# A change to a kernel

A Trainium2 kernel in Tile for eight cores. Each change is traced through the code before it is run; then its result is given, and at the end why.

## The inputs

From the reference program:

~~~python
kernel_name = 'mk_adaln_d1_jaxref_r8_604416'
~~~

The reference program's inputs, by name, type and shape, before any split over the cores:

~~~text
L0_attn_x: bfloat16 [32, 256, 128]
L0_attn_w_qkv: bfloat16 [384, 128]
L0_attn_b_qkv: bfloat16 [384]
L0_attn_w1_write: bfloat16 [64, 128]
L0_attn_w2_write: bfloat16 [64, 128]
L0_attn_w1_read: bfloat16 [64, 128]
L0_attn_w2_read: bfloat16 [64, 128]
L0_attn_w_out: bfloat16 [128, 128]
L0_attn_b_out: bfloat16 [128]
L0_attn_decay_logits: bfloat16 [16]
L0_attn_bias_scale: bfloat16 [16]
L0_ffn_Wg: bfloat16 [128, 8]
L0_ffn_W1: bfloat16 [8, 128, 256]
L0_ffn_W2: bfloat16 [8, 128, 256]
L0_ffn_W3: bfloat16 [8, 256, 128]
L0_c: bfloat16 [32, 128]
L0_wmod: bfloat16 [128, 768]
~~~

## The kernel

This version passes the check below.

~~~python
from concourse import mybir
import concourse.bass as bass
A = mybir.AluOpType
AF = mybir.ActivationFunctionType
AX = mybir.AxisListType
F = mybir.dt.float32
BF = mybir.dt.bfloat16
HF = mybir.dt.float16
SH = ("core_a", "core_b", "hbm")
def input_shard_spec():
    return {"L0_attn_x": (SH, None, None), "L0_c": (SH, None)}
def bcast(ap, axis, n):
    ap = ap.unsqueeze(axis)
    shape = list(ap.shape)
    shape[axis] = n
    return ap.to_broadcast(shape)
def kernel(tc, ins, outs):
    nc = tc.nc
    V, S, G, T = nc.vector, nc.scalar, nc.gpsimd, nc.tensor
    NB = 4
    x_d = ins["L0_attn_x"]
    out_v = outs[0].rearrange("(r b) (p n) d -> b p r (n d)", r=8, n=2)
    from contextlib import ExitStack
    with ExitStack() as es:
        cp = es.enter_context(tc.sbuf_pool(name="const", bufs=1))
        wk = es.enter_context(tc.sbuf_pool(name="work", bufs=2))
        big = es.enter_context(tc.sbuf_pool(name="big", bufs=3))
        dr = es.enter_context(tc.tile_pool(name="dram", bufs=1, space=bass.MemoryType.DRAM))
        ET = mybir.EngineType
        ms = es.enter_context(ExitStack())
        ms.enter_context(tc.manual_schedule(engines={ET.PE, ET.Activation, ET.DVE, ET.Pool, ET.SP}))
        x = cp.tile([128, NB, 2, 128], BF, name="x")
        def load_x(eng, b0, b1):
            eng.dma_start(out=x[:, b0:b1].rearrange("p b n d -> p b (n d)"), in_=x_d[b0:b1].rearrange("b (p n) d -> p b (n d)", n=2))
        c_sb = cp.tile([4, 128], BF, name="c_sb")
        wmod = cp.tile([128, 768], BF, name="wmod")
        wraw = cp.tile([128, 5, 128], BF, name="wraw")
        load_x(nc.sync, 0, 1)
        S.dma_start(out=c_sb[:], in_=ins["L0_c"][:, :])
        S.dma_start(out=wmod[:], in_=ins["L0_wmod"][:, :])
        S.preload_act_table_set("natural_log_exp_and_others")
        G.dma_start(out=wraw[:, 0:3, :], in_=ins["L0_attn_w_qkv"].rearrange("(s p) d -> p s d", p=128))
        for i, nm in enumerate(["w1_read", "w2_read", "w1_write", "w2_write"]):
            nc.sync.dma_start(out=wraw[64 * (i % 2):64 * (i % 2) + 64, 3 + i // 2, :], in_=ins["L0_attn_" + nm][:, :])
        bq = cp.tile([128, 384], BF, name="bq")
        V.memset(bq[:], 0.0)
        nc.sync.dma_start(out=bq[0:1, :], in_=ins["L0_attn_b_qkv"][:].unsqueeze(0))
        dl = cp.tile([128, 2, 16], BF, name="dl")
        nc.sync.dma_start(out=dl[:, 0, :], in_=ins["L0_attn_decay_logits"][:].partition_broadcast(128))
        nc.sync.dma_start(out=dl[:, 1, :], in_=ins["L0_attn_bias_scale"][:].partition_broadcast(128))
        load_x(nc.sync, 1, 4)
        ident = cp.tile([128, 128], BF, name="ident")
        G.memset(ident[:].bitcast(F), 0.0)
        G.affine_select(ident[:], ident[:], pattern=[[1, 128]], compare_op=A.not_equal, fill=1.0, base=0, channel_multiplier=-1)
        epst = cp.tile([128, 1], F, name="epst")
        V.memset(epst[:], 1e-5)
        row0 = cp.tile([128, 128], HF, name="row0")
        V.memset(row0[:], 0.0)
        V.memset(row0[0:1, :], 1.0)
        hT = [cp.tile([128, 257], HF, name=f"hT{b}") for b in range(NB)]
        for b in range(NB):
            V.memset(hT[b][:, 0:1], 0.0)
        identh = cp.tile([128, 128], HF, name="identh")
        x1 = [cp.tile([128, 2, 128], F, name=f"x1_{b}") for b in range(NB)]
        h2T = [cp.tile([128, 256], HF, name=f"h2T{b}") for b in range(NB)]
        hw = [cp.tile([128, 8, 256], BF, name=f"hw{b}") for b in range(NB)]
        ys = [cp.tile([128, 256], BF, name=f"ys{b}") for b in range(NB)]
        ev = [cp.tile([128, 8, 256], BF, name=f"ev{b}") for b in range(NB)]
        gab = cp.tile([128, NB, 2, 128], F, name="gab")
        wo = cp.tile([128, NB, 128], HF, name="wo")
        woT = cp.tile([128, 128], BF, name="woT")
        mod = cp.tile([128, 6, 4], F, name="mod")
        wqkvT = cp.tile([128, 384], BF, name="wqkvT")
        wl = cp.tile([128, 2, 2, 6, 16], BF, name="wl")
        fac = cp.tile([128, 2, 2, 16], F, name="fac")
        wmf = cp.tile([128, 2, 128], F, name="wmf")
        scT = cp.tile([128, 4], F, name="scT")
        scb = cp.tile([128, 4], BF, name="scb")
        with tc.psum_pool(name="psU", bufs=1) as pu, tc.psum_pool(name="psA", bufs=1) as ps:
            def mt(shape, dt, name, tag="p"):
                return ps.tile(shape, dt, name=name, tag=tag, bufs={"p": 2, "z": 1}[tag])
            def stats(src, mv, n):
                st = wk.tile([128, n, 6], F, name="st", bufs=3)
                for i in range(n):
                    V.bn_stats(st[:, i, :], src[:, i, :])
                for i in range(n):
                    V.bn_aggr(mv[:, i, :], st[:, i, :])
            xn = [cp.tile([128, 2, 128], HF, name=f"xn{b}") for b in range(NB)]
            mv1 = cp.tile([128, NB, 2, 2], F, name="mv1")
            rs1 = cp.tile([128, NB, 2], F, name="rs1")
            nm1 = cp.tile([128, NB, 2], F, name="nm1")
            def norm1(b0, b1, E):
                for b in range(b0, b1):
                    stats(x[:, b], mv1[:, b], 2)
                rs, nm = rs1[:, b0:b1].rearrange("p b n -> p (b n)"), nm1[:, b0:b1].rearrange("p b n -> p (b n)")
                mv = mv1[:, b0:b1].rearrange("p b n s -> p (b n) s")
                S.activation(rs, mv[:, :, 1], AF.Ln, bias=epst[:])
                S.activation(rs, rs, AF.Exp, scale=-0.5)
                yield
                V.scalar_tensor_tensor(nm, mv[:, :, 0], -1.0, rs, op0=A.mult, op1=A.mult)
                for b in range(b0, b1):
                    for n in range(2):
                        E.tensor_scalar(xn[b][:, n, :], x[:, b, n, :], rs1[:, b, n:n + 1], nm1[:, b, n:n + 1], op0=A.mult, op1=A.add)
                yield
            ctp = mt([128, 4], BF, "ctp")
            T.transpose(ctp[:], c_sb[:], ident[0:4, 0:4])
            ce = cp.tile([128, 4], F, name="ce")
            S.activation(ce[:], ctp[:], AF.Exp, scale=-1.0)
            n0 = norm1(0, 1, V)
            next(n0)
            V.tensor_scalar_add(ce[:], ce[:], 1.0)
            V.reciprocal(ce[:], ce[:])
            V.tensor_tensor(scb[:], ctp[:], ce[:], op=A.mult)
            V.tensor_tensor(scT[:], ctp[:], ce[:], op=A.mult)
            next(n0)
            mp = mt([128, 6, 4], F, "mp", "z")
            for j in (0, 1, 3, 4):
                T.matmul(mp[:, j, :], lhsT=wmod[:, j * 128:(j + 1) * 128], rhs=scb[:], start=True, stop=True)
            tl = mt([128, 2, 128], BF, "tl")
            for i in range(2):
                T.transpose(tl[:, i, :], wraw[:, 3 + i, :], ident[:])
            mpv = mp[:].rearrange("p (a j) b -> p a j b", a=2)
            mov = mod[:].rearrange("p (a j) b -> p a j b", a=2)
            V.tensor_copy(mov[:, :, 0, :], mpv[:, :, 0, :])
            V.tensor_scalar_add(mov[:, :, 1, :], mpv[:, :, 1, :], 1.0)
            for rw in range(2):
                src = tl[:, rw, :].rearrange("p (w h c) -> p w c h", w=2, c=4)
                for w in range(2):
                    (S.copy if rw else V.tensor_copy)(wl[:, rw, w, 0:4, :], src[:, w])
                    (S.copy if rw else V.tensor_copy)(wl[:, rw, w, 4:6, :], src[:, w, 1:3, :])
            def w_qkv():
                tp = mt([128, 3, 128], BF, "tp", "z")
                for i in range(3):
                    T.transpose(tp[:, i, :], wraw[:, i, :], ident[:])
                S.mul(wqkvT[:, 0:128], tp[:, 0, :], 8 ** -0.5)
                S.copy(wqkvT[:, 128:384], tp[:, 1:3, :].rearrange("p a b -> p (a b)"))
            qtok = [cp.tile([128, 2, 2112], BF, name=f"qtok{i}") for i in range(2)]
            ktok = [cp.tile([128, 2, 8, 128], BF, name=f"ktok{i}") for i in range(2)]
            K2 = [cp.tile([128, 8, 128], BF, name=f"K2_{i}") for i in range(2)]
            vtok = [cp.tile([128, 2, 16, 9], HF, name=f"vtok{b}") for b in range(NB)]
            msk = cp.tile([128, 2, 64], BF, name="msk")
            pos = cp.tile([128, 2], F, name="pos")
            G.iota(pos[:], pattern=[[128, 2]], base=-128, channel_multiplier=1, allow_small_or_imprecise_dtypes=True)
            def zero_tok(i):
                for kb in range(2):
                    G.memset(qtok[i][:, kb, 0:2048].rearrange("p (h x) -> p h x", x=128)[:, :, 0:64].bitcast(F), 0.0)
                    G.memset(ktok[i][:, kb, :, 0:64].bitcast(F), 0.0)
            def mask_tok(i):
                for kb in range(2):
                    V.tensor_copy(qtok[i][:, kb, 0:2048].rearrange("p (h x) -> p h x", x=128)[:, :, 64:128], bcast(msk[:, 0], 1, 16))
                    V.tensor_copy(ktok[i][:, kb, :, 64:128], bcast(msk[:, 1], 1, 8))
            zero_tok(0)
            G.memset(msk[:], 0.0)
            G.memset(msk[:, 1, 0:31], 1.0)
            G.affine_select(msk[:, 0, 0:31], msk[:, 0, 0:31], pattern=[[-4, 31]], compare_op=A.is_ge, fill=-1e36, base=-4, channel_multiplier=1)
            G.affine_select(msk[:, 1, 0:31], msk[:, 1, 0:31], pattern=[[-4, 31]], compare_op=A.is_ge, fill=0.0, base=-4, channel_multiplier=1)
            for j in range(4):
                G.affine_select(msk[:, 0, 31:63], msk[:, 0, 31:63], pattern=[[-4, 32]], compare_op=A.not_equal, fill=2.0 ** (-34 * (j - 2)), base=-j, channel_multiplier=1)
                G.affine_select(msk[:, 1, 31:63], msk[:, 1, 31:63], pattern=[[-4, 32]], compare_op=A.not_equal, fill=-2.0 ** (17 + 34 * (j - 2)), base=-j, channel_multiplier=1)
            for b in range(NB):
                G.memset(vtok[b][:, :, :, 8:9], 1.0)
            bout = cp.tile([1, 128], BF, name="bout")
            wg = cp.tile([128, 8], BF, name="wg")
            w1 = cp.tile([128, 8, 256], BF, name="w1")
            w2 = cp.tile([128, 8, 256], BF, name="w2")
            w3 = cp.tile([128, 8, 2, 128], BF, name="w3")
            gbo = cp.tile([128, NB, 128], HF, name="gbo")
            tieb = cp.tile([128, 8], F, name="tieb")
            mhalf = cp.tile([128, 2], F, name="mhalf")
            euler = cp.tile([128, 2], F, name="euler")
            lnd = cp.tile([128, 16], F, name="lnd")
            arg = cp.tile([128, 2, 2, 16], F, name="arg")
            def decay():
                S.activation(lnd[:], dl[:, 0, :], AF.Exp, scale=-1.0)
                S.activation(lnd[:], lnd[:], AF.Ln, bias=1.0)
                yield
                for kb in range(2):
                    V.tensor_scalar(arg[:, kb, 0, :], lnd[:], pos[:, kb:kb + 1], -1.0, op0=A.mult, op1=A.mult)
                    V.tensor_scalar(arg[:, kb, 1, :], lnd[:], pos[:, kb:kb + 1], None, op0=A.mult)
                S.activation(fac[:], arg[:], AF.Exp)
                yield
                V.tensor_tensor(fac[:, :, 0, :], fac[:, :, 0, :], bcast(dl[:, 1, :], 1, 2), op=A.mult)
                yield
            def late_setup():
                nc.sync.dma_start_transpose(woT[:].unsqueeze(1), ins["L0_attn_w_out"][:, :])
                nc.sync.dma_start(out=bout[:], in_=ins["L0_attn_b_out"][:].unsqueeze(0))
                nc.sync.dma_start(out=wg[:], in_=ins["L0_ffn_Wg"][:, :])
                for i in range(2):
                    G.memset(K2[i][64:128].rearrange("p i x -> p (i x)").bitcast(F), 0.0)
                V.tensor_copy(identh[:], ident[:])
                G.memset(mhalf[:], -0.5)
                G.memset(euler[:], 2.718281828459045)
                G.iota(tieb[:], pattern=[[1, 8]], base=0, channel_multiplier=0, allow_small_or_imprecise_dtypes=True)
                G.tensor_scalar(tieb[:], tieb[:], -1e-6, 0.0, op0=A.mult, op1=A.add)
                G.memset(gbo[:].bitcast(F), 0.0)
                S.copy(wmf[:], wmod[:].rearrange("p (a j d) -> p a j d", a=2, j=3)[:, :, 2])
                yield
                gp = mt([4, 2, 128], F, "gp", "z")
                for i in range(2):
                    T.matmul(gp[:, i, :], lhsT=scT[:], rhs=wmf[:, i], start=True, stop=True)
                yield
                gm = cp.tile([4, 2, 128], F, name="gm")
                gs = cp.tile([4, 2, 128], F, name="gs")
                gv = cp.tile([4, 2, 128], F, name="gv")
                V.tensor_scalar(gs[:], gp[:], 0.0, 2.0, op0=A.is_ge, op1=A.mult)
                V.tensor_copy(gv[:], gp[:])
                V.scalar_tensor_tensor(gm[:], gv[:], -1.0, gv[:], op0=A.mult, op1=A.max)
                V.tensor_scalar_max(gm[:], gm[:], 0.25)
                V.scalar_tensor_tensor(gm[:], gs[:], -1.0, gm[:], op0=A.add, op1=A.mult)
                gd = dr.tile([4, 256], F, name="gd")
                nc.sync.dma_start(out=gd[:], in_=gm[:].rearrange("b a d -> b (a d)"))
                nc.sync.dma_start(out=gab[:].rearrange("p b a d -> p (b a d)"), in_=gd[:].rearrange("b x -> (b x)").partition_broadcast(128))
                yield
                yield
                yield
                G.tensor_tensor(gbo[0:1], gab[0:1, :, 0, :], bcast(bout[:], 1, NB), op=A.mult)
                G.tensor_tensor(wo[:], gab[:, :, 0, :], bcast(woT[:], 1, NB), op=A.mult)
                nc.sync.dma_start(out=w1[:], in_=ins["L0_ffn_W1"].rearrange("e d h -> d e h"))
                nc.sync.dma_start(out=w2[:], in_=ins["L0_ffn_W2"].rearrange("e d h -> d e h"))
                nc.sync.dma_start(out=w3[:].rearrange("p e k d -> p (e k) d"), in_=ins["L0_ffn_W3"].rearrange("e (k p) d -> p (e k) d", p=128))
                yield
            res = {}
            def q_(v, o):
                return v[..., o:o + 8]
            def phase_p(b):
                E = V if b == 0 else G
                xp = mt([128, 256], F, "xp")
                xpv = xp[:].rearrange("p (q n) -> p n q", n=2)
                for n in range(2):
                    T.matmul(xpv[:, n, :], lhsT=xn[b][:, n, :], rhs=ident[:], start=True, stop=True)
                if b == 0:
                    w_qkv()
                yield
                V.tensor_scalar(hT[b][:, 1:257], xp[:], mod[:, 1, b:b + 1], mod[:, 0, b:b + 1], op0=A.mult, op1=A.add)
                if b == 0:
                    V.tensor_scalar_mul(bq[0:1, 0:128], bq[0:1, 0:128], 8 ** -0.5)
                yield
                q, k, v = qtok[b % 2], ktok[b % 2], vtok[b]
                P = wk.tile([128, 2, 6, 2, 2, 16], BF, name="P")
                qkv = wk.tile([128, 2, 384], F, name="qkv")
                qv = q[:].rearrange("p k (w y) -> p k w y", w=2)[:, :, :, 0:1024].rearrange("p k w (i x) -> p k w i x", x=128)
                kv = k[:, :, :, 0:64].rearrange("p k i (w x) -> p k w i x", w=2)
                q5 = qkv[:, :, 0:128].rearrange("p k (w i e) -> p k w i e", w=2, e=8)
                k5 = qkv[:, :, 128:256].rearrange("p k (w i e) -> p k w i e", w=2, e=8)
                def split(kb):
                    for r in range(2):
                        G.tensor_copy(q_(qv[:, kb], 8 * r), q5[:, kb])
                        G.tensor_copy(q_(kv[:, kb], 16 * r), k5[:, kb])
                    G.tensor_tensor(q_(qv[:, kb], 16), q5[:, kb], q_(qv[:, kb], 0), op=A.subtract)
                    G.tensor_tensor(q_(kv[:, kb], 8), k5[:, kb], q_(kv[:, kb], 0), op=A.subtract)
                for kb in range(2):
                    cur = hT[b][:, 1 + 128 * kb:129 + 128 * kb]
                    prv = hT[b][:, 128 * kb:128 + 128 * kb]
                    pb = mt([128, 2, 6, 2, 16], F, "pb")
                    pbv = pb[:].rearrange("p w c r h -> p (w c) r h")
                    T.matmul(pbv[:, :, 0, :], lhsT=cur, rhs=wl[:, 0].rearrange("p w c h -> p (w c h)"), start=True, stop=True)
                    T.matmul(pbv[:, 6:12, 1, :], lhsT=cur, rhs=wl[:, 1, 1].rearrange("p c h -> p (c h)"), start=True, stop=True)
                    T.matmul(pbv[:, 0:6, 1, :], lhsT=prv, rhs=wl[:, 1, 0].rearrange("p c h -> p (c h)"), start=True, stop=True)
                    S.copy(P[:].rearrange("p w c k r h -> p (w c) k (r h)")[:, :, kb, :], pbv.rearrange("p w r h -> p w (r h)"))
                    pa = mt([128, 384], F, "pa")
                    T.matmul(pa[:], lhsT=cur, rhs=wqkvT[:], start=True, stop=False)
                    T.matmul(pa[:], lhsT=row0[:], rhs=bq[:], start=False, stop=True)
                    if kb == 0:
                        V.tensor_copy(qkv[:, kb, :], pa[:])
                    else:
                        S.copy(qkv[:, kb, :], pa[:])
                    yield
                    if kb == 0 and b > 0:
                        split(0)
                p1 = P[:, 0].rearrange("p c k r h -> p c (k r h)")
                p2 = P[:, 1].rearrange("p c k r h -> p c (k r h)")
                L = wk.tile([128, 6, 64], BF, name="L")
                Y = wk.tile([128, 6, 64], BF, name="Y")
                G.tensor_tensor(Y[:, 0:3], p1[:, 1:4], bcast(p2[:, 0], 1, 3), op=A.mult)
                E.tensor_tensor(Y[:, 3:6], p1[:, 3:6], p2[:, 2:5], op=A.mult)
                V.tensor_tensor(L[:, 0:3], bcast(p1[:, 0], 1, 3), p2[:, 1:4], op=A.mult)
                V.tensor_tensor(L[:, 3:6], p1[:, 2:5], p2[:, 3:6], op=A.mult)
                if b > 0:
                    V.tensor_copy(v[:, :, :, 0:8], qkv[:, :, 256:384].rearrange("p k (h e) -> p k h e", e=8))
                    yield
                V.tensor_tensor(L[:], L[:], Y[:], op=A.subtract)
                E.tensor_tensor(Y[:], L[:], L[:], op=A.mult)
                if b == 0:
                    split(0)
                split(1)
                qk = wk.tile([128, 2, 16, 8], F, name="qk")
                qf = qkv[:, :, 0:128].rearrange("p k (h e) -> p k h e", e=8)
                kf = qkv[:, :, 128:256].rearrange("p k (h e) -> p k h e", e=8)
                if b > 0:
                    V.tensor_tensor(qk[:], qf, kf, op=A.mult)
                    yield
                ss = wk.tile([128, 64], F, name="ss")
                V.tensor_reduce(ss[:], Y[:].rearrange("p c m -> p m c"), axis=AX.X, op=A.add)
                V.tensor_scalar_max(ss[:], ss[:], 1e-24)
                S.activation(ss[:], ss[:], AF.Ln)
                S.activation(ss[:], ss[:], AF.Exp, scale=-0.5)
                if b == 0:
                    V.tensor_tensor(qk[:], qf, kf, op=A.mult)
                pd = wk.tile([128, 32], F, name="pd")
                V.tensor_reduce(pd[:], qk[:].rearrange("p k h e -> p (k h) e"), axis=AX.X, op=A.add)
                S.activation(pd[:], pd[:], AF.Exp)
                yield
                g = wk.tile([128, 2, 2, 16], F, name="g")
                V.tensor_tensor(g[:].rearrange("p k r h -> p (k r h)"), ss[:], fac[:].rearrange("p k r h -> p (k r h)"), op=A.mult)
                Lv = L[:].rearrange("p c (k r w i) -> p k r w i c", k=2, r=2, w=2)
                gv_ = g[:].rearrange("p k r (w i) -> p k r w i", w=2)
                Q = wk.tile([128, 2, 16, 128], BF, name="Q", bufs=3)
                K = wk.tile([128, 2, 8, 128], BF, name="K", bufs=3)
                for kb in range(2):
                    V.tensor_tensor(kv[:, kb, :, :, 24:27], Lv[:, kb, 1, :, :, 3:6], bcast(gv_[:, kb, 1], 3, 3), op=A.mult)
                    V.tensor_tensor(kv[:, kb, :, :, 27:30], Lv[:, kb, 1, :, :, 0:3], bcast(gv_[:, kb, 1], 3, 3), op=A.mult)
                    V.tensor_tensor(qv[:, kb, :, :, 24:30], Lv[:, kb, 0], bcast(gv_[:, kb, 0], 3, 6), op=A.mult)
                    nc.sync.dma_start_transpose(K[:, kb], k[:, kb].rearrange("p i x -> p (i x)"))
                    if kb == 0:
                        nc.sync.dma_start_transpose(Q[:, 0, 0:8], q[:, 0, 0:1024])
                        nc.sync.dma_start_transpose(Q[:, 0, 8:16], q[:, 0, 1024:2048])
                        nc.sync.dma_start(out=K2[b % 2][0:64], in_=K[0:64, 0])
                    else:
                        nc.sync.dma_start_transpose(Q[:, 1], q[:, 1, 0:2048])
                if b == 0:
                    V.tensor_copy(v[:, :, :, 0:8], qkv[:, :, 256:384].rearrange("p k (h e) -> p k h e", e=8))
                vd = wk.tile([128, 32, 9], BF, name="vd")
                G.tensor_tensor(vd[:], v[:].rearrange("p k h e -> p (k h) e"), bcast(pd[:], 2, 9), op=A.mult)
                res[b] = (Q, K, vd)
                yield
            TY = ((0, 0), (0, 1), (1, 1))
            su, pt = {}, {}
            def a_su(s):
                b, ty, h0 = s // 6, s % 6 // 2, 8 * (s % 2)
                Q, K, vd = res[b]
                kb, qb = TY[ty]
                ks = K2[b % 2] if ty == 1 else K[:, kb]
                u = su[s] = pu.tile([128, 8, 128], F, name="su", offset=4096 * (s % 2))
                for m in range(8):
                    T.matmul(u[:, m, :], lhsT=ks[:, m, :], rhs=Q[:, qb, h0 + m, :], start=m % 4 == 0, stop=m % 4 == 3, skip_group_check=True)
            def a_exp(s):
                p = pt[s] = big.tile([128, 8, 128], BF, name="pt", bufs=4)
                S.activation(p[:].rearrange("p m q -> p (m q)"), su.pop(s)[:].rearrange("p m q -> p (m q)"), AF.Exp)
            def a_pv(s):
                b, ty, h0 = s // 6, s % 6 // 2, 8 * (s % 2)
                kb, qb = TY[ty]
                if s % 6 == 0:
                    vd = res[b][2]
                    op = res[b, "op"] = ps.tile([128, 2, 16, 9], F, name="op", tag="op", bufs=1)
                    T.matmul(op[:].rearrange("p k h e -> p (k h e)"), lhsT=ident[:], rhs=vd[:].rearrange("p m e -> p (m e)"), start=True, stop=False, skip_group_check=True)
                op, p = res[b, "op"], pt.pop(s)
                for m in range(8):
                    T.matmul(op[:, qb, h0 + m, :], lhsT=p[:, m, :], rhs=vtok[b][:, kb, h0 + m, :], start=False, stop=s % 6 == 5 and m == 7, skip_group_check=True)
            def phase_z(b):
                op = res[b, "op"]
                om = op[:].rearrange("p k h e -> p (k h) e")
                rc = wk.tile([128, 32], F, name="rc")
                V.reciprocal(rc[:], om[:, :, 8])
                o = wk.tile([128, 2, 128], HF, name="o")
                V.tensor_tensor(o[:].rearrange("p k (h e) -> p (k h) e", e=8), om[:, :, 0:8], bcast(rc[:], 2, 8), op=A.mult)
                yield
                to = mt([128, 2, 128], HF, "to", "z")
                for kb in range(2):
                    T.transpose(to[:, kb, :], o[:, kb, :], identh[:])
                oT = wk.tile([128, 256], HF, name="oT")
                V.tensor_copy(oT[:], to[:].rearrange("p k t -> p (k t)"))
                yield
                wp = mt([128, 2, 128], F, "wp", "z")
                for n in range(2):
                    T.matmul(wp[:, n, :], lhsT=row0[:], rhs=gbo[:, b, :], start=True, stop=False)
                    T.matmul(wp[:, n, :], lhsT=oT[:].rearrange("p (q n) -> p n q", n=2)[:, n, :], rhs=wo[:, b, :], start=False, stop=True)
                V.tensor_tensor(x1[b][:], wp[:], x[:, b], op=A.add)
                yield
                mv = wk.tile([128, 2, 2], F, name="mv")
                rs = wk.tile([128, 2], F, name="rs")
                nm = wk.tile([128, 2], F, name="nm")
                stats(x1[b], mv, 2)
                G.tensor_scalar(rs[:], mv[:, :, 1], 1.0, 1e-5, op0=A.mult, op1=A.add)
                G.tensor_tensor(rs[:], rs[:], mhalf[:], op=A.pow)
                yield
                V.scalar_tensor_tensor(nm[:], mv[:, :, 0], -1.0, rs[:], op0=A.mult, op1=A.mult)
                xn2 = wk.tile([128, 2, 128], HF, name="xn2")
                for n in range(2):
                    V.tensor_scalar(xn2[:, n, :], x1[b][:, n, :], rs[:, n:n + 1], nm[:, n:n + 1], op0=A.mult, op1=A.add)
                yield
                th = mt([128, 2, 128], HF, "th", "z")
                for n in range(2):
                    T.transpose(th[:, n, :], xn2[:, n, :], identh[:])
                V.tensor_scalar(h2T[b][:], th[:].rearrange("p n t -> p (n t)"), mod[:, 4, b:b + 1], mod[:, 3, b:b + 1], op0=A.mult, op1=A.add)
                yield
                lp = mt([128, 2, 8], F, "lp", "z")
                for n in range(2):
                    T.matmul(lp[:, n, :], lhsT=h2T[b][:, 128 * n:128 * n + 128], rhs=wg[:], start=True, stop=True)
                lg = wk.tile([128, 2, 8], F, name="lg")
                V.tensor_tensor(lg[:], lp[:], bcast(tieb[:], 1, 2), op=A.add)
                mx = wk.tile([128, 2, 8], F, name="mx")
                for n in range(2):
                    V.max(mx[:, n, :], lg[:, n, :])
                ed = wk.tile([128, 2], F, name="ed")
                V.tensor_tensor(ed[:], mx[:, :, 1], mx[:, :, 0], op=A.subtract)
                G.tensor_tensor(ed[:], euler[:], ed[:], op=A.pow)
                yield
                k1 = wk.tile([128, 2, 8], F, name="k1")
                k2 = wk.tile([128, 2, 8], F, name="k2")
                V.tensor_tensor(k2[:], lg[:], mx[:, :, 1:2].to_broadcast([128, 2, 8]), op=A.is_ge)
                V.tensor_tensor(k1[:], lg[:], mx[:, :, 0:1].to_broadcast([128, 2, 8]), op=A.is_ge)
                wt = wk.tile([128, 3, 2], F, name="wt")
                V.tensor_scalar_add(wt[:, 0], ed[:], 1.0)
                V.reciprocal(wt[:, 0], wt[:, 0])
                V.tensor_tensor(wt[:, 1], ed[:], wt[:, 0], op=A.mult)
                V.tensor_tensor(wt[:, 2], wt[:, 0], wt[:, 1], op=A.subtract)
                cw = wk.tile([128, 2, 8], BF, name="cw")
                V.tensor_tensor(k2[:], k2[:], bcast(wt[:, 1], 2, 8), op=A.mult)
                V.tensor_tensor(k1[:], k1[:], bcast(wt[:, 2], 2, 8), op=A.mult)
                V.tensor_tensor(cw[:], k1[:], k2[:], op=A.add)
                yield
                tcw = mt([8, 2, 128], BF, "tcw", "z")
                for n in range(2):
                    T.transpose(tcw[:, n, :], cw[:, n, :], ident[:])
                cwT = wk.tile([8, 256], BF, name="cwT")
                V.tensor_copy(cwT[:], tcw[:].rearrange("p n t -> p (n t)"))
                cd = dr.tile([8, 256], BF, name=f"cd{b}")
                nc.sync.dma_start(out=cd[:], in_=cwT[:])
                for _ in range(3):
                    yield
                wb = big.tile([128, 8, 256], BF, name="wb", bufs=2)
                nc.sync.dma_start(out=wb[:].rearrange("p e t -> p (e t)"), in_=cd[:].rearrange("e t -> (e t)").partition_broadcast(128))
                for _ in range(4):
                    yield
                G.tensor_tensor(hw[b][:], wb[:], bcast(h2T[b][:], 1, 8), op=A.mult)
                yield
            M = {}
            def m_uv(j):
                b, e = j // 8, j % 8
                u = pu.tile([128, 2, 256], F, name="u", offset=4096 * (j % 2))
                v = pu.tile([128, 2, 256], F, name="v", offset=4096 * (j % 2) + 2048)
                M[j] = (u, v)
                for m in range(2):
                    T.matmul(u[:, m, :], lhsT=w1[:, e, 128 * m:128 * m + 128], rhs=h2T[b][:], start=True, stop=True)
                for m in range(2):
                    T.matmul(v[:, m, :], lhsT=w2[:, e, 128 * m:128 * m + 128], rhs=hw[b][:, e, :], start=True, stop=True)
            def m_act(j):
                u, v = M.pop(j)
                sl = wk.tile([128, 2, 256], BF, name="silu", bufs=3)
                hh = wk.tile([128, 2, 256], BF, name="hh", bufs=3)
                S.activation(sl[:], u[:], AF.Silu)
                V.tensor_tensor(hh[:], sl[:], v[:], op=A.mult)
                M[j] = hh
            def m_y(j):
                b, e = j // 8, j % 8
                if e == 0:
                    M["y", b] = mt([128, 2, 128], F, "yp")
                yp, hh = M["y", b], M.pop(j)
                for m in range(2):
                    for n in range(2):
                        T.matmul(yp[:, n, :], lhsT=hh[:, m, 128 * n:128 * n + 128], rhs=w3[:, e, m, :], start=(e == 0 and n == 0 and m == 0), stop=(e == 7 and m == 1), skip_group_check=True)
            def m_out(b):
                yt = wk.tile([128, 2, 128], F, name="yt")
                V.tensor_tensor(yt[:], M["y", b][:], bcast(gab[:, b, 1, :], 1, 2), op=A.mult)
                (V if b == NB - 1 else G).tensor_tensor(ys[b][:].rearrange("p (n d) -> p n d", n=2), yt[:], x1[b][:], op=A.add)
            def m_slot(j, last):
                if j + 1 <= last:
                    m_uv(j + 1)
                if j >= 1:
                    m_y(j - 1)
                if j <= last:
                    m_act(j)
                if j % 8 == 0 and j:
                    m_out(j // 8 - 1)
            bg = []
            def step():
                for g_ in list(bg):
                    if next(g_, 0) == 0:
                        bg.remove(g_)
            ET = mybir.EngineType
            start = {3: [phase_p(3)], 6: [phase_z(0)], 12: [phase_z(1)], 18: [phase_z(2)], 24: [phase_z(3)]}
            bg.append(phase_p(0))
            bg.append(decay())
            nr = norm1(1, 4, G)
            step()
            step()
            mask_tok(0)
            step()
            step()
            step()
            next(nr)
            zero_tok(1)
            step()
            next(nr)
            bg.append(phase_p(1))
            mask_tok(1)
            for i in range(3):
                step()
            bg.append(late_setup())
            for i in range(3):
                step()
            bg.append(phase_p(2))
            while 1 not in res:
                step()
            a_su(0)
            for t in range(25):
                if t < 23:
                    a_su(t + 1)
                if t >= 1:
                    a_pv(t - 1)
                if t < 24:
                    a_exp(t)
                bg += start.get(t, [])
                step()
            m_uv(0)
            for j in range(9):
                m_slot(j, 9)
                step()
            while bg:
                step()
            ms.close()
            with tc.collective(replica_groups=[list(range(8))], shared_outs=[e[:] for e in ev], sems=NB) as cc:
                def send(b):
                    cc.remote_dma_broadcast_einops(ev[b][:], ys[b][:], remote_sem=cc.sems[b], repeat="R p f -> S p R f")
                send(0)
                with tc.manual_schedule(engines={ET.PE, ET.Activation, ET.DVE}):
                    for j in range(9, 33):
                        m_slot(j, 31)
                        if j % 8 == 0 and j > 8:
                            send(j // 8 - 1)
                for b in range(NB):
                    cc.wait_inc(cc.sems[b], 16, acquire=[ev[b][:]])
                    nc.sync.dma_start(out=out_v[b], in_=ev[b][:])
~~~

## The check

Each version is built for the chip and then run in the instruction-level simulator with its race detector on. The run must end, and the outputs must be finite and agree with the reference within bounds. A version can fail by a data race, a semaphore race, a deadlock, NaN or inf, wrong values, a read of memory that it has not written, or a refusal by the build. The simulator fills memory that was never written with NaN and refuses most reads of bytes that still belong to an earlier tile. Tile gives a tile its slot at its first write; tiles of one tag take their slots in the order in which the code first writes them, while other ready work may be reordered; a deadlock over slots is found when the kernel is built.

## Change 1, to the kernel above

~~~diff
--- before.py
+++ after.py
@@ -61,6 +61,9 @@
         for b in range(NB):
             V.memset(hT[b][:, 0:1], 0.0)
         identh = cp.tile([128, 128], HF, name="identh")
+        K2 = [cp.tile([128, 8, 128], BF, name=f"K2_{i}") for i in range(2)]
+        for i in range(2):
+            V.memset(K2[i][64:128].rearrange("p i x -> p (i x)").bitcast(F), 0.0)
         x1 = [cp.tile([128, 2, 128], F, name=f"x1_{b}") for b in range(NB)]
         h2T = [cp.tile([128, 256], HF, name=f"h2T{b}") for b in range(NB)]
         hw = [cp.tile([128, 8, 256], BF, name=f"hw{b}") for b in range(NB)]
@@ -136,7 +139,6 @@
                 S.copy(wqkvT[:, 128:384], tp[:, 1:3, :].rearrange("p a b -> p (a b)"))
             qtok = [cp.tile([128, 2, 2112], BF, name=f"qtok{i}") for i in range(2)]
             ktok = [cp.tile([128, 2, 8, 128], BF, name=f"ktok{i}") for i in range(2)]
-            K2 = [cp.tile([128, 8, 128], BF, name=f"K2_{i}") for i in range(2)]
             vtok = [cp.tile([128, 2, 16, 9], HF, name=f"vtok{b}") for b in range(NB)]
             msk = cp.tile([128, 2, 64], BF, name="msk")
             pos = cp.tile([128, 2], F, name="pos")
@@ -185,8 +187,6 @@
                 nc.sync.dma_start_transpose(woT[:].unsqueeze(1), ins["L0_attn_w_out"][:, :])
                 nc.sync.dma_start(out=bout[:], in_=ins["L0_attn_b_out"][:].unsqueeze(0))
                 nc.sync.dma_start(out=wg[:], in_=ins["L0_ffn_Wg"][:, :])
-                for i in range(2):
-                    G.memset(K2[i][64:128].rearrange("p i x -> p (i x)").bitcast(F), 0.0)
                 V.tensor_copy(identh[:], ident[:])
                 G.memset(mhalf[:], -0.5)
                 G.memset(euler[:], 2.718281828459045)
@@ -224,6 +224,8 @@
                 return v[..., o:o + 8]
             def phase_p(b):
                 E = V if b == 0 else G
+                if b:
+                    yield from norm1(b, b + 1, G)
                 xp = mt([128, 256], F, "xp")
                 xpv = xp[:].rearrange("p (q n) -> p n q", n=2)
                 for n in range(2):
@@ -243,9 +245,10 @@
                 q5 = qkv[:, :, 0:128].rearrange("p k (w i e) -> p k w i e", w=2, e=8)
                 k5 = qkv[:, :, 128:256].rearrange("p k (w i e) -> p k w i e", w=2, e=8)
                 def split(kb):
+                    cpy = S.copy if b == 0 and kb == 1 else G.tensor_copy
                     for r in range(2):
-                        G.tensor_copy(q_(qv[:, kb], 8 * r), q5[:, kb])
-                        G.tensor_copy(q_(kv[:, kb], 16 * r), k5[:, kb])
+                        cpy(q_(qv[:, kb], 8 * r), q5[:, kb])
+                        cpy(q_(kv[:, kb], 16 * r), k5[:, kb])
                     G.tensor_tensor(q_(qv[:, kb], 16), q5[:, kb], q_(qv[:, kb], 0), op=A.subtract)
                     G.tensor_tensor(q_(kv[:, kb], 8), k5[:, kb], q_(kv[:, kb], 0), op=A.subtract)
                 for kb in range(2):
@@ -271,7 +274,7 @@
                 p2 = P[:, 1].rearrange("p c k r h -> p c (k r h)")
                 L = wk.tile([128, 6, 64], BF, name="L")
                 Y = wk.tile([128, 6, 64], BF, name="Y")
-                G.tensor_tensor(Y[:, 0:3], p1[:, 1:4], bcast(p2[:, 0], 1, 3), op=A.mult)
+                E.tensor_tensor(Y[:, 0:3], p1[:, 1:4], bcast(p2[:, 0], 1, 3), op=A.mult)
                 E.tensor_tensor(Y[:, 3:6], p1[:, 3:6], p2[:, 2:5], op=A.mult)
                 V.tensor_tensor(L[:, 0:3], bcast(p1[:, 0], 1, 3), p2[:, 1:4], op=A.mult)
                 V.tensor_tensor(L[:, 3:6], p1[:, 2:5], p2[:, 3:6], op=A.mult)
@@ -468,30 +471,28 @@
                     if next(g_, 0) == 0:
                         bg.remove(g_)
             ET = mybir.EngineType
-            start = {3: [phase_p(3)], 6: [phase_z(0)], 12: [phase_z(1)], 18: [phase_z(2)], 24: [phase_z(3)]}
+            start = {1: [late_setup()], 0: [phase_p(2)], 5: [phase_p(3)], 6: [phase_z(0)], 12: [phase_z(1)], 18: [phase_z(2)], 24: [phase_z(3)]}
             bg.append(phase_p(0))
-            bg.append(decay())
-            nr = norm1(1, 4, G)
-            step()
+            dec = decay()
+            step()
+            step()
+            next(dec)
             step()
             mask_tok(0)
-            step()
-            step()
-            step()
-            next(nr)
+            next(dec)
+            step()
+            next(dec)
+            step()
+            step()
             zero_tok(1)
-            step()
-            next(nr)
             bg.append(phase_p(1))
+            step()
             mask_tok(1)
-            for i in range(3):
-                step()
-            bg.append(late_setup())
-            for i in range(3):
-                step()
-            bg.append(phase_p(2))
-            while 1 not in res:
-                step()
+            step()
+            step()
+            step()
+            step()
+            step()
             a_su(0)
             for t in range(25):
                 if t < 23:
~~~

### Trace

1. Hunks in order.
   - K2 (two tiles in `cp`) moves up, and its upper half is zeroed by `V.memset` instead of `G.memset`. The old allocation and the old memset inside `late_setup` are removed.
   - `phase_p(b)` for b>0 begins with `yield from norm1(b, b + 1, G)`, which touches xn, mv1, rs1, nm1 and tag st.
   - `split` uses `S.copy` for b=0, kb=1, touching qtok[0] and ktok[0].
   - `Y[:, 0:3]` goes to engine E, which is V only for b=0.
   - The driver is redrawn: `decay` is stepped by hand, `nr` is gone, p(2) starts at t=0, `late_setup` at t=1 and p(3) at t=5, and the closing `while 1 not in res` loop is gone.

2. K2. The view `K2[i][64:128].rearrange("p i x -> p (i x)").bitcast(F)` is 512 fp32 on partitions 64..127. It is an aligned SBUF write by VectorE with no inputs, so the two-input quadrant hang of the Trainium skill cannot involve it as either party. Who fills rows 0:64? `nc.sync.dma_start(out=K2[b % 2][0:64], in_=K[0:64, 0])` does, in the last part of phase_p. The first reader is `a_su(2)`, with ty=1. Both halves are issued before it if p(0) reaches its last part first, which step 4 counts. The name exists before `phase_p` uses it, and the tile sizes are unchanged, so no space is added.

3. `yield from norm1`. norm1 yields None twice, and `next(g_, 0) == 0` is false for None, so the generator is not dropped early. With b0=b, b1=b+1 the views `rs1[:, b0:b1].rearrange("p b n -> p (b n)")` have shape [128,2], the same form as the passing `norm1(0, 1, V)`. Slices for different b are disjoint. xn[b] is written in the second part, and the matmul that reads `xn[b][:, n, :]` comes after norm1 is exhausted. x[:, 1:4] is loaded by the third `load_x`, early on SP. Tag st has 3 buffers and each tile is consumed within its own `stats` call, so slots free in code order.

4. Driver before the loop, by hand, with bg=[p0].
   - Step 1: xp and `w_qkv`. Step 2: hT[0] and the bq scaling.
   - `next(dec)`: lnd. Step 3: kb=0. `mask_tok(0)`. `next(dec)`: arg and fac. Step 4: kb=1. `next(dec)`: the fac multiply by dl.
   - Step 5: L, Y, both splits, ss, pd. Step 6: g reads fac, then the transposes, the K2[0] DMA, vd and res[0].
   - `zero_tok(1)`. p1 is appended. Step 7 ends p0 and runs norm1(1) part one. `mask_tok(1)`.
   - Step 8: norm1 part two. 9: xp. 10: hT[1]. 11: kb=0. 12: split(0) and kb=1.

   Is `decay` left unfinished? Its third `next` issues the last instruction before stopping at the final yield, so nothing is lost. fac is complete before step 6. `a_su(0)` needs res[0], which step 6 sets.

5. Is res[1] ready without the removed while loop?
   - p1 continues: t=0 L/Y and v, t=1 split(1) and qk, t=2 ss and pd, t=3 res[1]. First use is `a_su(6)`, called at t=5. Present.
   - p2: t=0,1 norm, t=2 xp, t=3 hT, t=4 kb0, t=5 kb1, t=6, 7, 8, then res[2] at t=9. `a_su(12)` is called at t=11. Present.
   - p3 starts at t=5 and sets res[3] at t=14. `a_su(18)` is called at t=17. Present, so no KeyError.

6. Is anything from `late_setup` read before it is issued?
   - t=1: woT, bout, wg, identh, mhalf, euler, tieb, gbo zeros, wmf. t=2: gp. t=3: gm, gd, gab. t=4 and t=5: bare yields. t=6: gbo[0:1], wo, w1..w3.
   - `phase_z(0)` joins at t=6 behind it. identh is used at t=7, gbo and wo at t=8, mhalf at t=9, wg and tieb at t=12. w1 is read by `m_uv(0)` after t=24.

   All follow their writers. gd is written by one SP DMA and read by the next through a Tile DRAM tile, so Tile's dependency tracking supplies the wait.

7. Token buffers. `zero_tok(0)` and `mask_tok(0)` precede p0's transposes. `zero_tok(1)` precedes step 12's split into qtok[1], and `mask_tok(1)` precedes the t=3 transposes. p2 reuses qtok[0] from t=5, after step 6's transposes, a tracked write-after-read. Columns 0:64 beyond the features stay zero and 64:128 stay masked.

8. `S.copy` in split(1). Input `q5[:, 1]` is SBUF fp32 [128,2,8,8] and the output is a strided bf16 view of the same shape, three free dims. The Trainium skill gives an operand a 4-D layout from dim 0 plus element steps, so it fits. All steps stay inside the partition row: the w=1 blocks begin at 1056, and the farthest written column is below 2112. The following `G.tensor_tensor(..., op=A.subtract)` reads the rounded value just written; that cross-engine dependency is tracked. The subtraction takes whatever rounding the copy gave, so the hi/lo pair is consistent. Copy is a filler function present in every table set, so no table is missing.

9. Slots under the manual order: could an earlier-issued write wait for a later-issued release?
   - Tag p (2): xp of p2 is written at t=2 and read at t=3, with no other p tile between, since p1's last pb and pa came at step 12. xp of p3 is written at t=7 and read at t=8, and p2's last pair was at t=5.
   - Tag z (1): mp is read before `tp`, `gp` at t=2 is read at t=3, and `to` comes at t=7. No overlap.
   - P and qkv (2): p2's at t=4 need p0's, last read at step 6. p3's at t=9 need p1's, last read by t=1.
   - vd (2): p2's at t=9 needs p0's, read by `a_pv(0)` at t=1. p3's at t=14 needs p1's, read by `a_pv(6)` at t=7.
   - Q and K (3): p3's at t=14 need p0's, last read by `a_su(5)` at t=4.
   - op (1): `phase_z(0)` reads it at t=6, before `a_pv(6)` at t=7.

   Every release is issued earlier than the write that waits, so no cycle forms across the engine queues.

10. SP order: at t=3 p1's transposes come first, then gd waiting on gm (VectorE) and gab waiting on gd. gm waits on gp, issued at t=2. None of these waits on a later SP item. All DMA transposes, woT included, are issued from SP, so the two-stream corruption the Trainium skill warns of does not arise.

11. `Y[:, 0:3]` on E: for b=0 both halves of Y are VectorE writes of bf16 SBUF operands starting at partition 0, and for b>0 nothing changes. `L - Y` follows in Tile's tracked order.

12. Weighing: data flow, lifetimes and operand forms all hold. The riskiest new access is `a_su(2)` reading K2[0] rows 64:128. It is closed by the early `V.memset(K2[i][64:128]...)`, with rows 0:64 filled in step 6. The next riskiest is the loss of the `while 1 not in res` guard, closed by res[1] at t=3 against its use at t=5. The forecast is a pass; the residue is some builder rule on the ScalarE copy's view.

Verdict before the run: it passes the check (chance of passing: 88 in 100).

### Result

The version passed the check.

## Why change 1 passed

A near version read memory that it had not written, or went out of bounds:

~~~text
concourse.bass_interp.WorkerFailure: Worker process crashed during simulation: 1 (exit code 1), 2 (exit code 1), 3 (exit code 1), 4 (exit code 1), 5 (exit code 1), 6 (exit code 1), 7 (exit code 1), 8 (exit code 1)
Worker 1 raised RuntimeError: Attempt to read data for sbuf tensor K2_0_229 (id: 63) accessed memory that's partially uninitialized
(The other workers' errors are in this exception's `raised`, and on stderr.)
~~~

From that version to this one:

~~~diff
--- before.py
+++ after.py
@@ -62,4 +62,7 @@
             V.memset(hT[b][:, 0:1], 0.0)
         identh = cp.tile([128, 128], HF, name="identh")
+        K2 = [cp.tile([128, 8, 128], BF, name=f"K2_{i}") for i in range(2)]
+        for i in range(2):
+            V.memset(K2[i][64:128].rearrange("p i x -> p (i x)").bitcast(F), 0.0)
         x1 = [cp.tile([128, 2, 128], F, name=f"x1_{b}") for b in range(NB)]
         h2T = [cp.tile([128, 256], HF, name=f"h2T{b}") for b in range(NB)]
@@ -137,5 +140,4 @@
             qtok = [cp.tile([128, 2, 2112], BF, name=f"qtok{i}") for i in range(2)]
             ktok = [cp.tile([128, 2, 8, 128], BF, name=f"ktok{i}") for i in range(2)]
-            K2 = [cp.tile([128, 8, 128], BF, name=f"K2_{i}") for i in range(2)]
             vtok = [cp.tile([128, 2, 16, 9], HF, name=f"vtok{b}") for b in range(NB)]
             msk = cp.tile([128, 2, 64], BF, name="msk")
@@ -186,6 +188,4 @@
                 nc.sync.dma_start(out=bout[:], in_=ins["L0_attn_b_out"][:].unsqueeze(0))
                 nc.sync.dma_start(out=wg[:], in_=ins["L0_ffn_Wg"][:, :])
-                for i in range(2):
-                    G.memset(K2[i][64:128].rearrange("p i x -> p (i x)").bitcast(F), 0.0)
                 V.tensor_copy(identh[:], ident[:])
                 G.memset(mhalf[:], -0.5)
~~~

The place most exposed was K2[0], rows 64:128. The redrawn driver starts `late_setup` from `start` at t=1, and inside the loop `a_su(t + 1)` comes before `bg += start.get(t, [])` and `step()`. So at t=1 `a_su(2)` is issued first. It has ty=1 and reads `ks = K2[b % 2]` over all 128 partitions.

In the near version the zeroing `G.memset(K2[i][64:128]...)` still stood in the first part of `late_setup`, so it was issued after that read. Only rows 0:64 had been written, by `nc.sync.dma_start(out=K2[b % 2][0:64], in_=K[0:64, 0])` in the last part of `phase_p(0)`. The message fits: K2_0 "partially uninitialized". It names the tensor but no instruction. Only `a_su` with ty=1 reads K2, and of those calls `a_su(2)` alone is issued before that memset, so it is the reader.

The lines that differ move the allocation up and zero with `V.memset` during setup, ahead of every `a_su`. In the kernel before the change, `late_setup` was stepped before `a_su(0)`, which protected the old memset.

The rule comes from the code and the message: dependency tracking can order a read only after a write issued before it.

The trace in hindsight. The forecast was right. Steps 2 and 12 decided it: both halves of K2[0] are written before `a_su(2)`, and step 12 names this as the riskiest access.

Step 3 is false where it says "x[:, 1:4] is loaded by the third `load_x`": there are two calls, and `load_x(nc.sync, 1, 4)` is the second. Its conclusion stands.

Recounted and holding: res[1] at t=3, res[2] at t=9 and res[3] at t=14, against first uses at t=5, 11 and 17; `late_setup` from t=1 to t=6.

The result settles the doubt left about the ScalarE copy's view for the build and the simulator; its behaviour on a chip was not run.

To carry over. When a setup generator is moved from before a software-pipelined loop into one of its trips, compare the trip and the place within it where each of its writes is issued with the first read of that buffer. A buffer filled in two halves by different code needs this check for each half.
